# FFN input transposes moved from TensorE to DMA transposes on the sync queue, and the tail's PSUM ring widened from six banks to eight

A Trainium2 kernel in raw Bass for eight cores, reviewed for correctness before it was run.

## The reference

~~~python
import numpy as np
import jax
import jax.numpy as jnp
def _softmax(x, axis=-1):
    return jax.nn.softmax(x, axis=axis)
def _gelu(x):
    return jax.nn.gelu(x, approximate=True)
def _silu(x):
    return jax.nn.silu(x)
def _sigmoid(x):
    return jax.nn.sigmoid(x)
def _layernorm(x, axis=-1, eps=1e-5):
    m = jnp.mean(x, axis=axis, keepdims=True)
    v = jnp.var(x, axis=axis, keepdims=True)
    return (x - m) / jnp.sqrt(v + eps)
def _scatter_add(tgt, idx, src, axis=0):
    return tgt.at[idx].add(src)
def _segment_sum(src, seg, n):
    return jax.ops.segment_sum(src, seg, n)
kernel_name = 'mk_sandwich_d1_jaxref_2048_fb4429'
def setup_inputs(seed: int = 0):
    np.random.seed(seed)
    _w = jnp.asarray
    def _L0_attn_setup():
        import jax, jax.numpy as jnp
        import numpy as np
        DIM = 2048
        HEADS = 32
        WINDOW = 8
        B = 4
        N = 197
        def _local_mask(w, n):
            i = jnp.arange(n)[:, None]
            j = jnp.arange(n)[None, :]
            d = jnp.abs(i - j).astype(jnp.float32)
            in_win = (j >= i - w) & (j < i + w)
            return jnp.where(in_win, (w - d / 2.0) / w, 0.0)
        key = jax.random.key(seed)
        k1, k2, k3, k4 = jax.random.split(key, 4)
        x = jax.random.normal(k1, (B, N, DIM), dtype=jnp.float32)
        qkv_w = jax.random.normal(k2, (3 * DIM, DIM), dtype=jnp.float32) * 0.02
        proj_w = jax.random.normal(k3, (DIM, DIM), dtype=jnp.float32) * 0.02
        proj_b = jax.random.normal(k4, (DIM,), dtype=jnp.float32) * 0.02
        return {'x': x, 'qkv_w': qkv_w, 'proj_w': proj_w, 'proj_b': proj_b}
    _L0_attn_in = _L0_attn_setup()
    def _L0_ffn_setup():
        import jax, jax.numpy as jnp
        import numpy as np
        D_IN = 2048
        D_OUT = 2048
        EPS = 1e-05
        key = jax.random.key(seed)
        k_x, k_w = jax.random.split(key)
        x = jax.random.normal(k_x, (8, 2048, D_IN), dtype=jnp.float32)
        weight = jax.random.normal(k_w, (D_OUT, D_IN), dtype=jnp.float32)
        gamma = jnp.ones((D_OUT,), dtype=jnp.float32)
        beta = jnp.zeros((D_OUT,), dtype=jnp.float32)
        ln_weight = jnp.ones((D_IN,), dtype=jnp.float32)
        ln_bias = jnp.zeros((D_IN,), dtype=jnp.float32)
        return {'x': x, 'weight': weight, 'gamma': gamma, 'beta': beta, 'ln_weight': ln_weight, 'ln_bias': ln_bias}
    _L0_ffn_in = _L0_ffn_setup()
    _d = {
        "L0_attn_x": _L0_attn_in["x"],
        "L0_attn_qkv_w": _L0_attn_in["qkv_w"],
        "L0_attn_proj_w": _L0_attn_in["proj_w"],
        "L0_attn_proj_b": _L0_attn_in["proj_b"],
        "L0_ffn_weight": _L0_ffn_in["weight"],
        "L0_ffn_gamma": _L0_ffn_in["gamma"],
        "L0_ffn_beta": _L0_ffn_in["beta"],
        "L0_ffn_ln_weight": _L0_ffn_in["ln_weight"],
        "L0_ffn_ln_bias": _L0_ffn_in["ln_bias"],
    }
    _x0 = _d["L0_attn_x"]
    _d["L0_attn_x"] = jax.random.normal(jax.random.fold_in(jax.random.key(seed), 1), (1, 8192, 2048), dtype=_x0.dtype)
    del _x0
    return _d
def reference(L0_attn_x, L0_attn_qkv_w, L0_attn_proj_w, L0_attn_proj_b, L0_ffn_weight, L0_ffn_gamma, L0_ffn_beta, L0_ffn_ln_weight, L0_ffn_ln_bias):
    def _L0_attn_ref(x, qkv_w, proj_w, proj_b):
        import jax, jax.numpy as jnp
        import numpy as np
        DIM = 2048
        HEADS = 32
        WINDOW = 8
        B = 4
        N = 197
        def _local_mask(w, n):
            i = jnp.arange(n)[:, None]
            j = jnp.arange(n)[None, :]
            d = jnp.abs(i - j).astype(jnp.float32)
            in_win = (j >= i - w) & (j < i + w)
            return jnp.where(in_win, (w - d / 2.0) / w, 0.0)
        Bb, Nn, C = x.shape
        H = HEADS
        hd = C // H
        scale = hd ** (-0.5)
        qkv = (x @ qkv_w.T).reshape(Bb, Nn, 3, H, hd).transpose(2, 0, 3, 1, 4)
        q, k, v = (qkv[0], qkv[1], qkv[2])
        attn = jnp.einsum('bhnd,bhmd->bhnm', q, k) * scale
        m = _local_mask(WINDOW, Nn)
        attn = jnp.where(m != 0.0, attn * m, -jnp.inf)
        attn = jax.nn.softmax(attn, axis=-1)
        out = jnp.einsum('bhnm,bhmd->bhnd', attn, v)
        out = out.transpose(0, 2, 1, 3).reshape(Bb, Nn, C)
        return out @ proj_w.T + proj_b
    def _L0_ffn_ref(x, weight, gamma, beta, ln_weight, ln_bias):
        import jax, jax.numpy as jnp
        import numpy as np
        D_IN = 2048
        D_OUT = 2048
        EPS = 1e-05
        mean = jnp.mean(x, axis=-1, keepdims=True)
        var = jnp.mean(jnp.square(x - mean), axis=-1, keepdims=True)
        xn = (x - mean) * jax.lax.rsqrt(var + EPS) * ln_weight + ln_bias
        quant_w = jnp.sign(weight)
        scale = jnp.max(jnp.abs(weight))
        out = jnp.einsum('bsk,ok->bso', xn, quant_w)
        return out * scale * gamma + beta
    x = L0_attn_x
    x = x + _layernorm(_L0_attn_ref(_layernorm(x, axis=-1), L0_attn_qkv_w, L0_attn_proj_w, L0_attn_proj_b), axis=-1)
    x = x + _layernorm(_L0_ffn_ref(_layernorm(x, axis=-1), L0_ffn_weight, L0_ffn_gamma, L0_ffn_beta, L0_ffn_ln_weight, L0_ffn_ln_bias), axis=-1)
    return x
~~~

## The kernel before

This version passed the check below.

Parts that the change does not touch are left out, as marked.

~~~python
import numpy as np
import ml_dtypes
import concourse.bass as bass
import concourse.mybir as mybir
from concourse.bass_utils import run_bass_kernel_spmd
F32 = mybir.dt.float32
BF16 = mybir.dt.bfloat16
FP8 = mybir.dt.float8e4
U8 = mybir.dt.uint8
AF = mybir.ActivationFunctionType
ALU = mybir.AluOpType
AX = mybir.AxisListType
D = 2048
HD = 64
NCORES = 8
OWN = 1024
HALO = 8
NT = 8
TOK = OWN + 2 * HALO
KWIN = 144
KG = 347
SW = NT * KWIN
PSTEP = 5 * 128
NEG = -1.0e30
EPS = 1e-5
SEQ = 8192
NB = 512
HALFW = 8 * NB
FULLW = 16 * NB
VROW = 8 * 128
V_ITEMS = ([(0, vt) for vt in range(8)] + [(0, 8)] + [(1, vt) for vt in range(8)]
           + [(2, vt) for vt in range(8)] + [(2, 8)] + [(3, vt) for vt in range(8)])
STEPS = 64
LAG_S = 3
LAG_T = LAG_S + 3
QUERIES = 2 * KWIN
ACT_APPLIES = (0, 5, 7)
LEAD = 1
FFN0 = 1 + NT - LEAD
SLOTS = FFN0 + NT
NBANK = 6
HS = 1024
ATT_STRIPS = 27
class Count:
    def __init__(self, nc, name):
        self.sem = nc.alloc_semaphore(name)
        self.n = 0
    def on(self, inst):
        self.n += 1
        inst.then_inc(self.sem, 1)
        return self.n
def build_program():
    nc = bass.Bass("TRN2", target_bir_lowering=False)
    x_hbm = nc.dram_tensor("x_shard", [OWN + 2 * HALO, D], F32, kind="ExternalInput").ap()
    qk_strips = nc.dram_tensor("qk_strips", [32, 128, 16, 128], F32, kind="ExternalInput").ap()
    v_w = nc.dram_tensor("v_w", [4, 128, FULLW], F32, kind="ExternalInput").ap()
    proj_wt = nc.dram_tensor("proj_wt", [4, 128, FULLW], F32, kind="ExternalInput").ap()
    ffn_wt = nc.dram_tensor("ffn_wt", [D, D], F32, kind="ExternalInput").ap()
    bias_bc = nc.dram_tensor("bias_bc", [3, 128, D], F32, kind="ExternalInput").ap()
    lnwb_bc = nc.dram_tensor("lnwb_bc", [2, 128, D], BF16, kind="ExternalInput").ap()
    masks = nc.dram_tensor("masks", [2, 128, SW], BF16, kind="ExternalInput").ap()
    ident_in = nc.dram_tensor("ident", [128, 128], BF16, kind="ExternalInput").ap()
    y_hbm = nc.dram_tensor("y_scratch", [OWN, D], F32, kind="Internal").ap()
    sc_scr = nc.dram_tensor("sc_scr", [1], F32, kind="Internal").ap()
    out_hbm = nc.dram_tensor("out", [OWN, D], F32, kind="ExternalOutput").ap()
    def sem(name):
        return nc.alloc_semaphore(name)
# ... lines 68 to 76 left out
    nc.alloc_sbuf_tensor("arena", [128, at_f + size_f - nc.sbuf_base], U8)
# ... lines 78 to 103 left out
    VTOK = place("VTOK", 16 * VROW, BF16, at_v)
# ... lines 105 to 111 left out
    QT = place("QT", 2 * OWN, BF16, at_f + 51840)
# ... lines 113 to 124 left out
    gam = place("gam", D, F32, at_wp)
    bet = place("bet", D, F32, at_wp + 8192)
    fbuf = place("fbuf", 3 * D, F32, at_wp + 16384)
    ybuf = place("ybuf", 2 * D, F32, at_wp + 40960)
    attnT3 = attnT[:].rearrange("p (k c) -> p k c", c=OWN)
    lnT3 = lnT[:].rearrange("p (k c) -> p k c", c=TOK)
    VTOK4 = VTOK[:].rearrange("p (h t c) -> p h t c", t=8, c=128)
    Vt4 = Vt[:].rearrange("p (h s c) -> p h s c", s=4, c=128)
    banks = [nc.alloc_psum_tensor(f"bank{i}", [128, NB], F32) for i in range(8)]
    vbanks = banks[0:4]
    tpx = [banks[4][:].bitcast(BF16), banks[5][:].bitcast(BF16)]
    qkbanks = banks[0:3]
    sbanks = banks[3:5]
    tbank = banks[5][:].bitcast(BF16)
    obank = banks[6]
    mbanks = [banks[7], banks[2], banks[0], banks[1], banks[3], banks[4]]
    tpe = [banks[5][:].bitcast(BF16), banks[6][:].bitcast(BF16)]
    ident_in_sem = sem("ident_in")
    consts = sem("consts")
    var_ready = sem("x_var_ready")
    padded = sem("padded")
    x_in = [sem(f"x_in{u}") for u in range(9)]
    rstd_ready = sem("x_rstd_ready")
    applied_v = sem("x_applied_v")
    applied_s = sem("x_applied_s")
    half_tx = sem("x_half_transposed")
    tx_v = sem("x_evacuated_v")
    tx_s = sem("x_evacuated_s")
    vq_in = [sem(f"v_w_quarter_in{i}") for i in range(4)]
    vw_in = [sem(f"v_w_in{ng}") for ng in range(1, 4)]
    tile_mm = sem("v_tile_mm")
    v_evv = sem("v_evacuated_v")
# ... lines 157 to 160 left out
    def xs(u):
        slot = (u - 1) % 5
        if u == 0:
            return xhalo[:]
        return xbuf[:, slot * D:(slot + 1) * D] if slot < 3 else (xbuf3 if slot == 3 else xbuf4)[:]
    def x_rows(u):
        return 2 * HALO if u == 0 else 128
    def x_applied(u):
        count = len([i for i in range(u + 1) if (i in ACT_APPLIES) == (u in ACT_APPLIES)])
        return (applied_s if u in ACT_APPLIES else applied_v), count
    def ls(u):
        return lnbf[:, u % 2 * D:(u % 2 + 1) * D]
    def mvc(u, i, n=1):
        return mv[:, 4 * u + i:4 * u + i + n]
    def x_evac(u, half):
        src = tpx[half].rearrange("p (k c) -> p k c", c=128)
        parts = [(0, 0, 8), (8, 8 + OWN, 8)] if u == 0 else [(0, 8 + 128 * (u - 1), 128)]
        return [(lnT3[:, half * 8:(half + 1) * 8, do:do + wd], src[:, :, so:so + wd]) for so, do, wd in parts]
# ... lines 179 to 241 left out
    def rtotal(g):
        return soft[:, (g % 4) * 12 + 8:(g % 4) * 12 + 12]
    def done_groups(G, half):
        return [n for n in range(5 * STEPS // 4) if step(G) and (16 * n + 15) // 10 == 2 * G + half]
    def o_out(g, h2):
# ... lines 247 to 256 left out
    def att_strip(G):
        kc, odd = divmod(G - 11, 4)
        i = 2 * kc + odd // 2
        return i if kc >= 0 and odd % 2 == 0 and i < ATT_STRIPS else None
    lead = [("p", t_, ng) for t_, ng in ((0, 0), (0, 1), (1, 0), (1, 1), (2, 0), (2, 1), (0, 2), (0, 3))]
    rest = [("p", t_, ng) for t_ in range(LEAD, NT) for ng in range(4) if ("p", t_, ng) not in lead]
    ffn = [("f", t_, ng) for t_ in range(NT) for ng in range(4)]
    order = lead + rest + ffn
# ... lines 265 to 269 left out
    gb_in = [sem("gam_in"), sem("bet_in")]
    bank_mm = sem("t_bank_mm")
    evacd = sem("t_evacd")
    xre_in = sem("t_xre_in")
    a_sq = sem("t_a_sq")
    a_var = sem("t_a_var")
    a_rstd = sem("t_a_rstd")
    y_var = sem("t_y_var")
    y_rstd = sem("t_y_rstd")
    f_var = sem("t_f_var")
    f_rstd = sem("t_f_rstd")
    y_made = sem("t_y_made")
    y_out = sem("t_y_out")
    y_sq = sem("t_y_sq")
    xn_made = sem("t_xn_made")
    half_tr = sem("t_half_transposed")
    tev_v = sem("t_tr_evac_v")
    tev_s = sem("t_tr_evac_s")
    col_max = sem("t_col_max")
    all_max = sem("t_all_max")
    max_out = sem("t_max_out")
    max_in = sem("t_max_in")
    y_in = [sem("t_y_in0"), sem("t_y_in1")]
    f_made = sem("t_f_made")
    last_made = sem("t_last_made")
    last_sq = sem("t_last_sq")
    last_y = sem("t_last_y")
    last_mean = sem("t_last_mean")
    last_centred = sem("t_last_centred")
    last_out = sem("t_last_out")
    f_sq = sem("t_f_sq")
    f_bias = sem("t_f_bias")
    f_normed = sem("t_f_normed")
    out_made = sem("t_out_made")
    out_done = [sem(f"t_out_done{i}") for i in range(3)]
    v_own = Count(nc, "v_own")
    s_own = Count(nc, "s_own")
    def sc(t_, i, n=1):
        return tst[:, t_ * 16 + i:t_ * 16 + i + n]
    def at(t_):
        return abuf[:, (t_ % 3) * D:(t_ % 3 + 1) * D]
    def xb(t_):
        return xnb[:, (t_ % 2) * D:(t_ % 2 + 1) * D]
    def ft(t_):
        return fbuf[:, (t_ % 3) * D:(t_ % 3 + 1) * D]
    def yt(t_):
        return ybuf[:, (t_ % 2) * D:(t_ % 2 + 1) * D]
    def bank(i):
        return mbanks[i % NBANK][:]
    def halfT(t_, half):
        return (attnT3[:, half * 8:(half + 1) * 8, 128 * t_:128 * t_ + 128],
                tpe[half].rearrange("p (k c) -> p k c", c=128))
    def block(ap, ng):
        return ap[:, ng * NB:(ng + 1) * NB]
    def tail_strips(s):
        return range(ATT_STRIPS + 3 * (s - 1), min(32, ATT_STRIPS + 3 * s)) if s >= 1 else range(0)
    def job(j):
        return 0 <= j < NT
    def turned(s):
        return s - 3 if job(s - 3) else None
    with nc.Block() as blk:
        @blk.sync
        def _(q):
            q.dma_start(out=xhalo[0:8, :], in_=x_hbm[0:8, :]).then_inc(x_in[0], 16)
            q.dma_start(out=xhalo[8:16, :], in_=x_hbm[OWN + HALO:OWN + 2 * HALO, :]).then_inc(x_in[0], 16)
            q.dma_start(out=ident[:], in_=ident_in).then_inc(ident_in_sem, 16)
            q.wait_ge(*x_applied(7))
            q.wait_ge(*x_applied(8))
            q.dma_start(out=maskm[:], in_=masks[0]).then_inc(mask_in[0], 16)
            q.dma_start(out=maskb[:], in_=masks[1]).then_inc(mask_in[1], 16)
            q.dma_start(out=projb[:], in_=bias_bc[0]).then_inc(projb_in, 16)
            for i in range(32):
                if i >= 2:
                    q.wait_ge(signed, i - 1)
                    q.wait_ge(amaxed, i - 1)
                q.dma_start(out=fw_slot(i), in_=fw_strip(i)).then_inc(fw_in[i % 2], 16)
            q.wait_ge(all_max, 1)
            q.dma_start(out=sc_scr[None, :], in_=srow[:]).then_inc(max_out, 16)
            q.wait_ge(max_out, 16)
            q.dma_start(out=scalev[:], in_=sc_scr[None, :].to_broadcast((128, 1))).then_inc(max_in, 16)
            q.wait_ge(bank_mm, gidx[("p", NT - 1, 3)] + 1)
            q.dma_start(out=gam[:], in_=bias_bc[1]).then_inc(gb_in[0], 16)
            q.dma_start(out=bet[:], in_=bias_bc[2]).then_inc(gb_in[1], 16)
            for t_ in range(NT):
                q.wait_ge(y_out, 16 * (t_ + 1))
                if t_ >= 2:
                    q.wait_ge(out_made, t_ - 1)
                q.dma_start(out=yt(t_), in_=y_hbm[128 * t_:128 * t_ + 128, :]).then_inc(y_in[t_ % 2], 16)
            for ng in range(4):
                q.wait_ge(out_made, NT + ng)
                q.dma_start(out=block(out_hbm[OWN - 128:OWN, :], ng), in_=block(ft(NT - 1), ng)).then_inc(last_out, 16)
            q.wait_ge(last_out, 64)
        @blk.gpsimd
        def _(g_):
            def load_x(u):
                if u >= 6:
                    g_.wait_ge(*x_applied(u - 5))
                g_.dma_start(out=xs(u), in_=x_hbm[HALO + 128 * (u - 1):HALO + 128 * u, :]).then_inc(x_in[u], 16)
            def load_quarter(i):
                c0 = i * 4 * NB
                g_.dma_start(out=vwbf[:, c0:c0 + 4 * NB], in_=v_w[0][:, c0:c0 + 4 * NB]).then_inc(vq_in[i], 16)
            def load_v(ng):
                g_.dma_start(out=vwbf[:, (ng % 2) * FULLW:(ng % 2 + 1) * FULLW], in_=v_w[ng]
# ... lines 373 to 420 left out
            for G in range(STEPS + LAG_T):
# ... lines 422 to 424 left out
                if G == STEPS:
                    g_.wait_ge(group_mm, 5 * STEPS // 4)
                    load_proj(2)
                    load_proj(3)
# ... lines 429 to 431 left out
                if step(r_):
# ... lines 433 to 437 left out
                    g_.tensor_mul(pu(r_), ts3(r_)[:, :, 0:128],
                                  rtotal(r_)[:, :, None].broadcast_to([128, 4, 128])).then_inc(normed, 1)
                if step(g):
                    bias(g, 0)
                    bias(g, 1)
            for s_ in range(1, SLOTS + 1):
# ... lines 444 to 447 left out
                if job(j):
                    g_.wait_ge(y_made, j + 1)
                    if j:
                        g_.wait_ge(y_out, 16 * j)
                    g_.dma_start(out=y_hbm[128 * j:128 * j + 128, :], in_=at(j)).then_inc(y_out, 16)
                    if j + 1 < NT:
                        g_.dma_start(out=xre[:], in_=x_hbm[HALO + 128 * (j + 1):HALO + 128 * (j + 2), :]
                                     ).then_inc(xre_in, 16)
                u = s_ - FFN0 - 1
                if 0 <= u < NT - 1:
                    g_.wait_ge(out_made, u + 1)
                    g_.dma_start(out=out_hbm[128 * u:128 * u + 128, :], in_=ft(u)).then_inc(out_done[u % 3], 16)
            for i in range(3):
                g_.wait_ge(out_done[i], 16 * len(range(i, NT - 1, 3)))
        @blk.tensor
        def _(t):
            def x_transposes(u):
                t.wait_ge(*x_applied(u))
                rows = x_rows(u)
                for half in range(2):
                    if u:
                        t.wait_ge(tx_v if half == 0 else tx_s, u)
                    for k8 in range(8):
                        kc = half * 8 + k8
                        last = t.transpose(tpx[half][:, k8 * 128:k8 * 128 + rows],
                                           ls(u)[0:rows, kc * 128:(kc + 1) * 128], ident[0:rows, 0:rows])
                    last.then_inc(half_tx, 1)
            def v_bank_free(n):
                if n >= 4:
# ... lines 477 to 479 left out
            def v_tile(n, k0, k1):
# ... lines 481 to 493 left out
                if k1 == 16:
                    last.then_inc(tile_mm, 1)
            def v_halos(n):
                ng = V_ITEMS[n][0]
# ... lines 498 to 501 left out
                for k8 in range(8):
                    for q in range(4):
                        kc = q // 2 * 8 + k8
                        last = t.matmul(vbanks[n % 4][32 * q:32 * q + 2 * HALO, :],
                                        lnT[:, kc * TOK + OWN:kc * TOK + OWN + 2 * HALO],
                                        vwbf[:, (q % 2) * FULLW + kc * NB:(q % 2) * FULLW + (kc + 1) * NB],
                                        start=(k8 == 0), stop=(k8 == 7))
                last.then_inc(tile_mm, 1)
            def qk(n0, n1):
                for n in range(n0, n1):
# ... lines 512 to 530 left out
                    if kc == 15:
                        last.then_inc(group_mm, 1)
            def scores(g, i):
                ph, b = g // 4, 2 * (g % 4) + i
# ... lines 535 to 543 left out
            def transposes(g):
                t.wait_ge(normed, g + 1)
                if g:
                    t.wait_ge(p_ev, g)
                for u in range(4):
                    t.transpose(tbank[:, u * 128:u * 128 + 128], pu(g)[:, u, :], ident[:])
                last = t.transpose(tbank[:, 512:640], p_ends(g), rolled[:])
                last.then_inc(p_tr, 1)
            def values(g):
                ph = g // 4
                t.wait_ge(p_ev, g + 1)
                if g == 0:
                    t.wait_ge(vt_made, 56)
                else:
                    t.wait_ge(o_evv, g)
                    t.wait_ge(o_evs, g)
                for i in range(2):
                    t.matmul(obank[:, i * 256:i * 256 + 256], VTOK4[:, ph, 2 * (g % 4) + i, :],
                             pt(g)[:, i * 256:i * 256 + 256], start=(i == 0), stop=False)
                last = t.matmul(obank[:].rearrange("p (u c) -> p u c", c=128)[:, :, 112:128], Vt4[:, ph, g % 4, :],
                                ptail[:, (g % 2) * 64:(g % 2) * 64 + 64], start=False, stop=True)
                last.then_inc(o_mm, 1)
            def tail_mm(i, k0, k1):
                stage, t_, ng = order[i]
                for kc in range(k0, k1):
                    if i < 4 and kc in (0, 14, 15):
                        t.wait_ge(o_evv, 4 * max(kc + 1, 14))
                        t.wait_ge(o_evs, 4 * max(kc + 1, 14))
                    if kc == 0:
                        if stage == "p" and t_ < 3:
                            t.wait_ge(wp_in[ng], 16)
                        if i >= NBANK:
                            t.wait_ge(evacd, i - NBANK + 1)
                        elif i == 1 or i == 3:
                            t.wait_ge(k_evv, 45 + k_through[i + 1])
                            t.wait_ge(k_evs, 45 + k_through[i + 1])
                        elif i == 2:
                            t.wait_ge(q_ev, 32)
                        elif i >= 4:
                            t.wait_ge(masked, 2 * STEPS + i - 5)
                    rhs = (Wp[:, (ng * 16 + kc) * NB:(ng * 16 + kc + 1) * NB] if stage == "p"
                           else Wf[:, kc * 2 * VROW + ng * NB:kc * 2 * VROW + (ng + 1) * NB])
                    last = t.matmul(bank(i), attnT[:, kc * OWN + 128 * t_:kc * OWN + 128 * t_ + 128], rhs,
                                    start=(kc == 0), stop=(kc == 15))
                if k1 == 16:
                    last.then_inc(bank_mm, 1)
            t.wait_ge(ident_in_sem, 16)
            x_transposes(0)
            x_transposes(1)
            x_transposes(2)
            v_part(0, 0)
            x_transposes(3)
            v_part(1, 0)
            v_part(0, 1)
            v_part(1, 1)
            v_part(2, 0)
# ... lines 600 to 628 left out
            for n in range(8, len(V_ITEMS)):
                if V_ITEMS[n][1] == 8:
                    v_halos(n)
                else:
                    v_tile(n, 0, 16)
            t.wait_ge(padded, 4)
            for G in range(STEPS + LAG_T):
                g, h = G - LAG_S, G - LAG_T
                def between(part):
                    if step(G):
                        qk(20 * G + 5 * part, 20 * G + 5 * part + 5)
                    else:
                        p = 4 * (G - STEPS) + part
                        for i, kc in early[p * 56 // (4 * LAG_T):(p + 1) * 56 // (4 * LAG_T)]:
                            tail_mm(i, kc, kc + 1)
# ... lines 644 to 649 left out
                between(2)
                if step(g):
                    scores(g, 1)
                between(3)
                if step(h):
                    values(h)
            for i in range(4):
                tail_mm(i, 14, 16)
            for i in range(4, len(lead)):
                tail_mm(i, 0, 16)
            for s_ in range(1, SLOTS):
                stage, t_ = ("p", s_ - 1 + LEAD) if s_ < FFN0 else ("f", s_ - FFN0)
                if s_ == FFN0:
                    t.wait_ge(signed, 32)
                if stage == "f":
                    t.wait_ge(tev_v, t_ + 1)
                    t.wait_ge(tev_s, t_ + 1)
                for ng in range(4):
                    if gidx[(stage, t_, ng)] >= len(lead):
                        tail_mm(gidx[(stage, t_, ng)], 0, 16)
                    j = turned(s_)
                    if ng == 0 and j is not None:
                        t.wait_ge(xn_made, j + 1)
                        for half in range(2):
                            if j:
                                t.wait_ge(tev_v if half == 0 else tev_s, j)
                            for k8 in range(8):
                                kc = half * 8 + k8
                                last = t.transpose(tpe[half][:, k8 * 128:(k8 + 1) * 128],
                                                   xb(j)[:, kc * 128:(kc + 1) * 128], ident[:])
                            last.then_inc(half_tr, 1)
        @blk.scalar
        def _(s):
            def x_copy(u):
                s.wait_ge(half_tx, 2 * u + 2)
                for dst, src in x_evac(u, 1):
                    last = s.copy(dst, src)
                last.then_inc(tx_s, 1)
            def v_copy(n):
                s.wait_ge(tile_mm, n + 1)
                if V_ITEMS[n][1] == 8:
                    if n > 8:
                        s.wait_ge(*v_evacuated(8))
                    for i in range(2):
                        s.copy(vhal[32 * i:32 * i + 2 * HALO, :],
                               vbanks[n % 4][64 + 32 * i:64 + 32 * i + 2 * HALO, :]).then_inc(v_half, 1)
                    return
                dst, src = v_evac(n)
                s.copy(dst, src).then_inc(v_evs, 1)
            def k_copy(gg):
                ph, gi = divmod(gg, 5)
                is_k, c0, wd = groups[gi]
                if is_k:
                    s.wait_ge(group_mm, gg + 1)
                    if ph >= 2:
                        s.wait_ge(score_mm, 8 * (ph - 1))
                    s.copy(ktz(ph)[64:128, 1, c0:c0 + wd], qkbanks[gg % 3][64:128, 0:wd]).then_inc(k_evs, 1)
            def sign(i):
                if i < ATT_STRIPS:
                    s.wait_ge(o_mm, 4 * (i // 2 + 1))
                s.wait_ge(fw_in[i % 2], 16 * (i // 2 + 1))
                s.activation(fw_sign(i), fw_slot(i), AF.Sign, saturate=False).then_inc(signed, 1)
            def rstd(dst, src, n, ready, eps, scale=1.0):
                s.wait_ge(ready, n)
                s.wait_ge(s_own.sem, s_own.on(s.activation(dst, src, AF.Ln, bias=eps[:], scale=scale)))
                return s.activation(dst, dst, AF.Exp, scale=-0.5)
            def x_rstd(u):
# ... lines 717 to 756 left out
            for G in range(STEPS + LAG_T + 1):
                m, h, o = G - LAG_S - 1, G - LAG_T, G - LAG_T - 1
                if step(h):
# ... lines 760 to 763 left out
                    for i in range(2):
                        last = s.copy(pt_end(h, i), tbank[64 * i:64 * i + 64, 512:528][:, None, :].broadcast_to([64, 2, 16]))
                    last.then_inc(p_ev, 1)
                if step(o):
                    s.wait_ge(o_mm, o + 1)
                    dst, src = o_out(o, 1)
                    s.copy(dst, src).then_inc(o_evs, 1)
                for gg in done_groups(G - 1, 1):
                    k_copy(gg)
                if step(m):
                    s.wait_ge(maxed, m + 1)
                    for u in range(4):
                        last = s.activation(ts3(m)[:, u, :], ts3(m)[:, u, :], AF.Exp, bias=neg_max(m)[:, u:u + 1],
                                            accum_out=total(m)[:, u:u + 1])
                    last.then_inc(exped, 1)
                for gg in done_groups(G, 0):
                    k_copy(gg)
                if att_strip(G) is not None:
                    sign(att_strip(G))
            for s_ in range(1, SLOTS + 1):
# ... lines 784 to 792 left out
                if 0 <= u < NT - 1:
                    s.wait_ge(f_made, u + 1)
                    if job(j):
                        s.wait_ge(a_sq, j + 1)
                    elif j == NT:
                        s.wait_ge(y_sq, NT)
                    else:
                        s.wait_ge(f_sq, u)
                    s.activation(junk[:], ft(u), AF.Square, accum_out=sc(u, 14)).then_inc(f_sq, 1)
                if job(j):
                    rstd(sc(j, 7), sc(j, 6), j + 1, a_var, epsv).then_inc(a_rstd, 1)
                if 0 <= u < NT - 1:
# ... lines 805 to 807 left out
                if u == NT - 2:
                    s.wait_ge(f_sq, NT - 1)
                    for ng in range(4):
                        if ng == 3:
                            s.wait_ge(y_in[(NT - 1) % 2], 16 * ((NT - 1) // 2 + 1))
                            s.activation(yt(NT - 1), yt(NT - 1), AF.Identity, bias=sc(NT - 1, 8), scale=-1.0
                                         ).then_inc(last_y, 1)
                        s.wait_ge(last_made, ng + 1)
                        s.activation(block(junk, ng), block(ft(NT - 1), ng), AF.Square,
                                     accum_out=fin[:, 4 + ng:5 + ng]).then_inc(last_sq, 1)
                if u == NT - 1:
                    s.wait_ge(last_sq, 4)
                    s.wait_ge(f_var, NT)
                    s.wait_ge(s_own.sem, s_own.on(s.activation(fin[:, 11:12], fin[:, 7:8], AF.Ln, bias=fin[:, 12:13],
                                                              scale=1.0 / D)))
                    s.activation(fin[:, 11:12], fin[:, 11:12], AF.Exp, scale=-0.5).then_inc(f_rstd, 1)
                    s.wait_ge(last_mean, 1)
                    for ng in (2, 3):
                        s.activation(block(ft(u), ng), block(ft(u), ng), AF.Identity,
                                     bias=fin[:, 13:14]).then_inc(last_centred, 1)
                if turned(s_) is not None:
                    s.wait_ge(half_tr, 2 * turned(s_) + 2)
                    dst, src = halfT(turned(s_), 1)
                    s.copy(dst, src).then_inc(tev_s, 1)
                if job(j):
                    s.wait_ge(y_made, j + 1)
                    s.wait_ge(a_sq, j + 1)
                    if job(u):
                        s.wait_ge(f_sq, u + 1)
                    s.activation(junk[:], at(j), AF.Square, accum_out=sc(j, 10)).then_inc(y_sq, 1)
                    rstd(sc(j, 12), sc(j, 12), j + 1, y_var, eps2, 1.0 + EPS).then_inc(y_rstd, 1)
        @blk.vector
        def _(v):
            def then(inst):
                v.wait_ge(v_own.sem, v_own.on(inst))
            def x_stats(u):
                rows = x_rows(u)
                v.wait_ge(x_in[u], 32 if u == 0 else 16)
                for c in range(4):
                    done = v_own.on(v.bn_stats(bnst[0:rows, 24 * u + 6 * c:24 * u + 6 * c + 6],
                                               xs(u)[:, c * NB:(c + 1) * NB]))
                v.wait_ge(v_own.sem, done)
                if u not in ACT_APPLIES:
                    v.bn_aggr(mvc(u, 0, 2)[0:rows], bnst[0:rows, 24 * u:24 * u + 24]).then_inc(var_ready, 1)
                    return
                then(v.bn_aggr(mvc(u, 0, 2)[0:rows], bnst[0:rows, 24 * u:24 * u + 24]))
                v.tensor_scalar(mvc(u, 0)[0:rows], mvc(u, 0)[0:rows], -1.0, None, ALU.mult).then_inc(var_ready, 1)
            def x_apply(u):
                if u >= 2:
                    v.wait_ge(half_tx, 2 * (u - 2) + 2)
                v.wait_ge(rstd_ready, len([i for i in range(u + 1) if i not in ACT_APPLIES]))
                v.tensor_scalar(ls(u), xs(u), mvc(u, 0), mvc(u, 2), ALU.subtract, ALU.mult).then_inc(applied_v, 1)
            def x_copy(u):
                v.wait_ge(half_tx, 2 * u + 1)
                for dst, src in x_evac(u, 0):
                    last = v.tensor_copy(dst, src)
                last.then_inc(tx_v, 1)
            def v_copy(n):
                ng, vt = V_ITEMS[n]
                v.wait_ge(tile_mm, n + 1)
                if vt == 8:
                    v.wait_ge(vt_clear, 1)
                    for i in range(2):
                        v.wait_ge(v_half, 2 * (n // 16) + i + 1)
                        rows = slice(32 * i, 32 * i + 2 * HALO)
                        for h2 in range(2):
                            cols = slice(64 * h2, 64 * h2 + 64)
                            last = v.tensor_add(v_end(ng + i, 7, h2),
                                                vbanks[n % 4][rows, :].rearrange("p (h c) -> p h c", c=128)[:, :, cols],
                                                vhal[rows, :].rearrange("p (h c) -> p h c", c=128)[:, :, cols])
                    last.then_inc(v_evv, 1)
                    return
                dst, src = v_evac(n)
                v.tensor_copy(dst, src).then_inc(v_evv, 1)
            def mask(g, i):
                if i == 0 and g >= 3:
# ... lines 884 to 932 left out
            v.tensor_copy(rolled[:, 0:16], ident[:, 112:128])
            v.tensor_copy(rolled[:, 16:128], ident[:, 0:112]).then_inc(padded, 1)
            v_copy(6)
            v.memset(KTz[:], 0.0).then_inc(padded, 1)
# ... lines 937 to 943 left out
            for G in range(STEPS + LAG_T + 1):
# ... lines 945 to 950 left out
                if step(h):
                    v.wait_ge(o_mm, h + 1)
                    dst, src = o_out(h, 0)
                    v.tensor_copy(dst, src).then_inc(o_evv, 1)
                if step(g):
                    mask(g, 0)
# ... lines 957 to 978 left out
            def stats_of(total_, squares, mean, var, sq_sem, n, var_sem):
                then(v.tensor_scalar(mean, total_, 1.0 / D, None, ALU.mult))
                then(v.tensor_mul(total_, mean, mean))
                v.wait_ge(sq_sem, n)
# ... lines 983 to 988 left out
            for s_ in range(1, SLOTS + 1):
                j, c, u, p = s_ - 1, s_ - 2, s_ - FFN0, s_ - FFN0 - 1
                def take(ng):
                    if s_ < FFN0:
                        if ng == 0 and s_ >= 3:
                            v.wait_ge(y_out, 16 * (s_ - 2))
                        if ("p", s_, ng) not in lead:
                            evac(s_, ng)
                    elif s_ < SLOTS:
                        evac_ffn(u, ng)
                    if u == NT - 1:
                        v.wait_ge(evacd, gidx[("f", u, ng)] + 1)
                        v.scalar_tensor_tensor(block(ft(u), ng), block(ft(u), ng), 1.0, block(bet, ng), ALU.mult, ALU.add,
                                               accum_out=fin[:, ng:ng + 1]).then_inc(last_made, 1)
                if s_ == 3:
                    v.wait_ge(amaxed, 32)
                    v.reduce_max(colmax[:], amaxc[:, 0:32], axis=AX.X).then_inc(col_max, 1)
                if job(c):
                    v.wait_ge(y_sq, c + 1)
                    then(v.scalar_tensor_tensor(ymid[:], at(c), sc(c, 11), lnw[:], ALU.subtract, ALU.mult))
                    v.wait_ge(y_rstd, c + 1)
                    if c >= 2:
                        v.wait_ge(half_tr, 2 * (c - 2) + 2)
                    v.scalar_tensor_tensor(xb(c), ymid[:], sc(c, 12), lnb[:], ALU.mult, ALU.add).then_inc(xn_made, 1)
                if s_ == FFN0:
                    v.wait_ge(max_in, 16)
                    v.wait_ge(gb_in[0], 16)
                    then(v.tensor_scalar(gam[:], gam[:], scalev[:], None, ALU.mult))
                    v.wait_ge(gb_in[1], 16)
                if job(j):
                    v.wait_ge(evacd, gidx[("p", j, 3)] + 1)
                    then(v.reduce_sum(sc(j, 9), sc(j, 0, 4), axis=AX.X))
                    stats_of(sc(j, 9), sc(j, 4), sc(j, 5), sc(j, 6), a_sq, j + 1, a_var)
                for i in tail_strips(s_):
                    amax(i)
                take(0)
                if p == NT - 1:
                    v.wait_ge(last_made, 4)
# ... lines 1027 to 1034 left out
                    v.scalar_tensor_tensor(fin[:, 12:13], fin[:, 9:10], -1.0 / (D * D), fin[:, 10:11],
                                           ALU.mult, ALU.add).then_inc(f_var, 1)
                    v.tensor_scalar(fin[:, 13:14], fin[:, 8:9], -1.0 / D, None, ALU.mult).then_inc(last_mean, 1)
                    v.wait_ge(last_mean, 1)
                    v.wait_ge(last_sq, 4)
                    for ng in (0, 1):
                        centred = v_own.on(v.tensor_scalar(block(ft(p), ng), block(ft(p), ng), fin[:, 13:14], None, ALU.add))
                    v.wait_ge(v_own.sem, centred)
                    v.wait_ge(f_rstd, NT)
                    v.wait_ge(last_y, 1)
                    for ng in range(4):
                        if ng >= 2:
                            v.wait_ge(last_centred, ng - 1)
                        v.scalar_tensor_tensor(block(ft(p), ng), block(ft(p), ng), fin[:, 11:12], block(yt(p), ng),
                                               ALU.mult, ALU.subtract).then_inc(out_made, 1)
                    continue
                if job(p):
                    v.wait_ge(f_made, p + 1)
                    stats_of(sc(p, 13), sc(p, 14), sc(p, 15), sc(p, 14), f_sq, p + 1, f_var)
                if job(j):
                    v.wait_ge(a_rstd, j + 1)
                    v.tensor_mul(sc(j, 8), sc(j, 5), sc(j, 7))
                    v.wait_ge(xre_in, 16 * (j + 1))
                    v.wait_ge(a_sq, j + 1)
                    v.scalar_tensor_tensor(at(j), at(j), sc(j, 7), xre[:], ALU.mult, ALU.add,
                                           accum_out=sc(j, 9)).then_inc(y_made, 1)
                if job(p):
                    v.wait_ge(f_rstd, p + 1)
                    then(v.tensor_mul(sc(p, 15), sc(p, 15), sc(p, 14)))
                    v.tensor_scalar(sc(p, 15), sc(p, 15), sc(p, 8), -1.0, ALU.add, ALU.mult).then_inc(f_bias, 1)
                if turned(s_) is not None:
                    v.wait_ge(half_tr, 2 * turned(s_) + 1)
                    dst, src = halfT(turned(s_), 0)
                    v.tensor_copy(dst, src).then_inc(tev_v, 1)
                take(1)
                take(2)
                if job(j):
                    v.wait_ge(y_made, j + 1)
                    stats_of(sc(j, 9), sc(j, 10), sc(j, 11), sc(j, 12), y_sq, j + 1, y_var)
                if job(p):
                    v.wait_ge(y_in[p % 2], 16 * (p // 2 + 1))
                    v.wait_ge(f_normed, p + 1)
                    v.tensor_add(ft(p), ft(p), yt(p)).then_inc(out_made, 1)
                take(3)
                if 0 <= u < NT - 1:
                    v.wait_ge(evacd, gidx[("f", u, 3)] + 1)
                    v.scalar_tensor_tensor(ft(u), ft(u), 1.0, bet[:], ALU.mult, ALU.add,
                                           accum_out=sc(u, 13)).then_inc(f_made, 1)
    return nc
_NC_CACHE = {}
# ... lines 1085 to 1149 left out
~~~

## The change

The change takes the transposes of the normalised FFN input off TensorE, and their evacuation copies off VectorE and ScalarE. Each tile `xb(j)` is now turned by one DMA transpose straight into its columns of `attnT`, counted on the new semaphore `xn_tr`. The two PSUM banks that held transpose results join `mbanks`, so `NBANK` becomes 8 and TensorE can run further ahead of evacuation. The sync queue's order is rearranged so that each turn is issued early enough for its FFN tile, and `yt` loads are interleaved with the last turns.

~~~diff
--- before.py
+++ after.py
@@ -37,9 +37,9 @@
 ACT_APPLIES = (0, 5, 7)
 LEAD = 1
 FFN0 = 1 + NT - LEAD
 SLOTS = FFN0 + NT
-NBANK = 6
+NBANK = 8
 HS = 1024
 ATT_STRIPS = 27
 class Count:
     def __init__(self, nc, name):
@@ -136,10 +136,9 @@
     qkbanks = banks[0:3]
     sbanks = banks[3:5]
     tbank = banks[5][:].bitcast(BF16)
     obank = banks[6]
-    mbanks = [banks[7], banks[2], banks[0], banks[1], banks[3], banks[4]]
-    tpe = [banks[5][:].bitcast(BF16), banks[6][:].bitcast(BF16)]
+    mbanks = [banks[7], banks[2], banks[0], banks[1], banks[3], banks[4], banks[5], banks[6]]
     ident_in_sem = sem("ident_in")
     consts = sem("consts")
     var_ready = sem("x_var_ready")
     padded = sem("padded")
@@ -281,11 +280,9 @@
     y_made = sem("t_y_made")
     y_out = sem("t_y_out")
     y_sq = sem("t_y_sq")
     xn_made = sem("t_xn_made")
-    half_tr = sem("t_half_transposed")
-    tev_v = sem("t_tr_evac_v")
-    tev_s = sem("t_tr_evac_s")
+    xn_tr = sem("t_xn_transposed")
     col_max = sem("t_col_max")
     all_max = sem("t_all_max")
     max_out = sem("t_max_out")
     max_in = sem("t_max_in")
@@ -315,19 +312,14 @@
     def yt(t_):
         return ybuf[:, (t_ % 2) * D:(t_ % 2 + 1) * D]
     def bank(i):
         return mbanks[i % NBANK][:]
-    def halfT(t_, half):
-        return (attnT3[:, half * 8:(half + 1) * 8, 128 * t_:128 * t_ + 128],
-                tpe[half].rearrange("p (k c) -> p k c", c=128))
     def block(ap, ng):
         return ap[:, ng * NB:(ng + 1) * NB]
     def tail_strips(s):
         return range(ATT_STRIPS + 3 * (s - 1), min(32, ATT_STRIPS + 3 * s)) if s >= 1 else range(0)
     def job(j):
         return 0 <= j < NT
-    def turned(s):
-        return s - 3 if job(s - 3) else None
     with nc.Block() as blk:
         @blk.sync
         def _(q):
             q.dma_start(out=xhalo[0:8, :], in_=x_hbm[0:8, :]).then_inc(x_in[0], 16)
@@ -342,20 +334,33 @@
                 if i >= 2:
                     q.wait_ge(signed, i - 1)
                     q.wait_ge(amaxed, i - 1)
                 q.dma_start(out=fw_slot(i), in_=fw_strip(i)).then_inc(fw_in[i % 2], 16)
+            def turn(j):
+                q.wait_ge(xn_made, j + 1)
+                q.dma_start_transpose(out=attnT3[:, :, 128 * j:128 * j + 128], in_=xb(j)).then_inc(xn_tr, 16)
+            def load_y(t_):
+                q.wait_ge(y_out, 16 * (t_ + 1))
+                if t_ >= 2:
+                    q.wait_ge(out_made, t_ - 1)
+                q.dma_start(out=yt(t_), in_=y_hbm[128 * t_:128 * t_ + 128, :]).then_inc(y_in[t_ % 2], 16)
+            turn(0)
+            turn(1)
             q.wait_ge(all_max, 1)
             q.dma_start(out=sc_scr[None, :], in_=srow[:]).then_inc(max_out, 16)
             q.wait_ge(max_out, 16)
             q.dma_start(out=scalev[:], in_=sc_scr[None, :].to_broadcast((128, 1))).then_inc(max_in, 16)
+            for j in range(2, 6):
+                turn(j)
             q.wait_ge(bank_mm, gidx[("p", NT - 1, 3)] + 1)
             q.dma_start(out=gam[:], in_=bias_bc[1]).then_inc(gb_in[0], 16)
             q.dma_start(out=bet[:], in_=bias_bc[2]).then_inc(gb_in[1], 16)
-            for t_ in range(NT):
-                q.wait_ge(y_out, 16 * (t_ + 1))
-                if t_ >= 2:
-                    q.wait_ge(out_made, t_ - 1)
-                q.dma_start(out=yt(t_), in_=y_hbm[128 * t_:128 * t_ + 128, :]).then_inc(y_in[t_ % 2], 16)
+            load_y(0)
+            load_y(1)
+            turn(6)
+            turn(7)
+            for t_ in range(2, NT):
+                load_y(t_)
             for ng in range(4):
                 q.wait_ge(out_made, NT + ng)
                 q.dma_start(out=block(out_hbm[OWN - 128:OWN, :], ng), in_=block(ft(NT - 1), ng)).then_inc(last_out, 16)
             q.wait_ge(last_out, 64)
@@ -578,10 +583,15 @@
                             t.wait_ge(k_evv, 45 + k_through[i + 1])
                             t.wait_ge(k_evs, 45 + k_through[i + 1])
                         elif i == 2:
                             t.wait_ge(q_ev, 32)
-                        elif i >= 4:
+                        elif i == 7:
+                            t.wait_ge(o_evv, STEPS)
+                            t.wait_ge(o_evs, STEPS)
+                        elif i == 4 or i == 5:
                             t.wait_ge(masked, 2 * STEPS + i - 5)
+                        elif i == 6:
+                            t.wait_ge(p_ev, STEPS)
                     rhs = (Wp[:, (ng * 16 + kc) * NB:(ng * 16 + kc + 1) * NB] if stage == "p"
                            else Wf[:, kc * 2 * VROW + ng * NB:kc * 2 * VROW + (ng + 1) * NB])
                     last = t.matmul(bank(i), attnT[:, kc * OWN + 128 * t_:kc * OWN + 128 * t_ + 128], rhs,
                                     start=(kc == 0), stop=(kc == 15))
@@ -661,24 +671,12 @@
                 stage, t_ = ("p", s_ - 1 + LEAD) if s_ < FFN0 else ("f", s_ - FFN0)
                 if s_ == FFN0:
                     t.wait_ge(signed, 32)
                 if stage == "f":
-                    t.wait_ge(tev_v, t_ + 1)
-                    t.wait_ge(tev_s, t_ + 1)
+                    t.wait_ge(xn_tr, 16 * (t_ + 1))
                 for ng in range(4):
                     if gidx[(stage, t_, ng)] >= len(lead):
                         tail_mm(gidx[(stage, t_, ng)], 0, 16)
-                    j = turned(s_)
-                    if ng == 0 and j is not None:
-                        t.wait_ge(xn_made, j + 1)
-                        for half in range(2):
-                            if j:
-                                t.wait_ge(tev_v if half == 0 else tev_s, j)
-                            for k8 in range(8):
-                                kc = half * 8 + k8
-                                last = t.transpose(tpe[half][:, k8 * 128:(k8 + 1) * 128],
-                                                   xb(j)[:, kc * 128:(kc + 1) * 128], ident[:])
-                            last.then_inc(half_tr, 1)
         @blk.scalar
         def _(s):
             def x_copy(u):
                 s.wait_ge(half_tx, 2 * u + 2)
@@ -824,12 +822,8 @@
                     s.wait_ge(last_mean, 1)
                     for ng in (2, 3):
                         s.activation(block(ft(u), ng), block(ft(u), ng), AF.Identity,
                                      bias=fin[:, 13:14]).then_inc(last_centred, 1)
-                if turned(s_) is not None:
-                    s.wait_ge(half_tr, 2 * turned(s_) + 2)
-                    dst, src = halfT(turned(s_), 1)
-                    s.copy(dst, src).then_inc(tev_s, 1)
                 if job(j):
                     s.wait_ge(y_made, j + 1)
                     s.wait_ge(a_sq, j + 1)
                     if job(u):
@@ -1007,9 +1001,9 @@
                     v.wait_ge(y_sq, c + 1)
                     then(v.scalar_tensor_tensor(ymid[:], at(c), sc(c, 11), lnw[:], ALU.subtract, ALU.mult))
                     v.wait_ge(y_rstd, c + 1)
                     if c >= 2:
-                        v.wait_ge(half_tr, 2 * (c - 2) + 2)
+                        v.wait_ge(xn_tr, 16 * (c - 1))
                     v.scalar_tensor_tensor(xb(c), ymid[:], sc(c, 12), lnb[:], ALU.mult, ALU.add).then_inc(xn_made, 1)
                 if s_ == FFN0:
                     v.wait_ge(max_in, 16)
                     v.wait_ge(gb_in[0], 16)
@@ -1061,12 +1055,8 @@
                 if job(p):
                     v.wait_ge(f_rstd, p + 1)
                     then(v.tensor_mul(sc(p, 15), sc(p, 15), sc(p, 14)))
                     v.tensor_scalar(sc(p, 15), sc(p, 15), sc(p, 8), -1.0, ALU.add, ALU.mult).then_inc(f_bias, 1)
-                if turned(s_) is not None:
-                    v.wait_ge(half_tr, 2 * turned(s_) + 1)
-                    dst, src = halfT(turned(s_), 0)
-                    v.tensor_copy(dst, src).then_inc(tev_v, 1)
                 take(1)
                 take(2)
                 if job(j):
                     v.wait_ge(y_made, j + 1)
~~~

## The check

The check is the build for the chip, then a run in the instruction-level simulator with its race detector on. The run must end, and the outputs must be finite and agree with the reference within bounds. The ways it can end:

A. it passes
B. a data race: two accesses to the same memory (SBUF, PSUM or DRAM) that nothing orders, a PSUM bank conflict among them
C. a semaphore race: a wait that different increments can meet, or an increment or clear that is not ordered with a wait and can change what the wait sees
D. deadlock or hang: instructions wait on each other for ever, whether the build finds the cycle, the simulator stops, or the run times out
E. NaN or inf turns up in an output or on the way
F. wrong values: finite, but they differ from the reference by more than the check allows
G. a read of memory that was never written or still holds another tile's data, or an access out of bounds
H. the build refuses the kernel: no space, an operand or instruction that the hardware rules do not allow, or a check of the builder such as low-precision accumulation
I. the chip stops the program with an error

## The review, before the run

**`xn_tr`: increments against waits (least trusted).** All eight transposes increment one semaphore: `dma_start_transpose(...).then_inc(xn_tr, 16)`. It is awaited at partial counts, by VectorE in `v.wait_ge(xn_tr, 16 * (c - 1))` and by TensorE in `t.wait_ge(xn_tr, 16 * (t_ + 1))`. Those waits name one particular transfer only if the next transfer cannot start before the previous one has finished.

- `turn(j)` waits only for `xn_made >= j + 1`.
- `turn(0)` is issued after VectorE's slot 2 and `turn(1)` after slot 3. For `c` = 0 and 1 VectorE takes no `xn_tr` wait, and nothing on the sync queue sits between the two turns. Both may be in flight together.
- VectorE at `c == 2` waits for 16. Part of `turn(0)`'s sixteen and part of `turn(1)`'s can make that count. `xb(2)` would then overwrite the slot `turn(0)` is still reading.
- The pattern repeats. `turn(3)` follows `xn_made >= 4`, whose writer waited for 32, which covers turns 0 and 1 only. `turn(2)` may be open while `turn(3)` counts, and the wait for 48 is ambiguous.
- TensorE's wait for 16 before `("f", 0, 0)` is likewise not tied to `turn(0)`.

The Trainium skill's page on DMA says up to sixteen engines each post their own +1, and that completion is not FIFO per issuing engine. It asks for one semaphore per in-flight slot.

The rest of the kernel keeps that rule. `fw_in[i % 2]` and `y_in[t_ % 2]` alternate on this same queue, and `gb_in` has two semaphores for two adjacent loads. The `y_out` stores share one, but gpsimd first executes `g_.wait_ge(y_out, 16 * j)`. `last_out` is shared and awaited only at its total of 64. The new turns have neither protection.

**`attnT` columns.** The projection reads tile `j` before its accumulators are evacuated, y is made and `xn_made` rises. The DMA overwrite is therefore ordered after those reads. Safe.

**New banks.** `i == 6` uses `banks[5]` and waits for `p_ev` at `STEPS`, the semaphore attention's `transposes` already used to reuse `tbank`. `i == 7` uses `banks[6]` and waits for both `o_evv` and `o_evs` at `STEPS`. Groups 4 and 5 keep their `masked` counts of 127 and 128. From `i == 8` the wait is `evacd >= i - 7`, which is the evacuation of group `i - 8`. Safe, given evacuation in `order`.

**Deadlock.** The last strip load needs 30 signs and 30 maxima, reached in slot 1, so `turn(0)` is not blocked. VectorE needs turns 0 to 5 at slots 4 to 9. Each waits for an `xn_made` from two slots earlier. Turns 2 to 5 also stand behind `all_max`, whose producer is not shown but follows `col_max` in slot 3. `gam` comes after `turn(5)`, whose `xn_made` of 6 is made in slot 7, before VectorE wants `gb_in` in slot 8. `load_y(0)` and `load_y(1)` precede turns 6 and 7. `load_y(2)` is needed only in slot 11, and `turn(7)` is ready from slot 9. No cycle found.

**Wp overlays.** `gam`, `bet` and the `yt` loads still follow the `bank_mm` wait for the last projection group. Safe.

**Transpose rules and layout.** The transfer is issued from SP, from a 128-partition tile to SBUF, and all transposes are on one stream. `xb` must be BF16 to match the old `tpe` transposes. The column offset of `256 * j` bytes keeps 32-byte alignment if the base has it. The output shape [128, 16, 128] against an input of [128, 2048] must mean `out[p, k, c] = in[c, 128k + p]`. The builder may refuse that form or order it otherwise, and the shown code cannot settle this.

**Numerics.** The transpose only moves BF16 values. No new rounding.

Chances: A 14%, B 8%, C 57%, D 2%, E 1%, F 4%, G 1%, H 12%, I 1%.

Forecast: C

## The result

The version failed with a semaphore race.

~~~text
SemaphoreRace: DVE (I-8460) waits for semaphore $181 t_xn_transposed >= 16, which can be met by SP (I-196) (incremented it to 16) and also by SP (I-198) (incremented it to 32): on hardware the wait may pass after either.
~~~

## The repair

A later version passed the same check. Against the failing version:

~~~diff
--- before.py
+++ after.py
@@ -275,19 +275,19 @@
     a_rstd = sem("t_a_rstd")
     y_var = sem("t_y_var")
     y_rstd = sem("t_y_rstd")
     f_var = sem("t_f_var")
     f_rstd = sem("t_f_rstd")
     y_made = sem("t_y_made")
     y_out = sem("t_y_out")
     y_sq = sem("t_y_sq")
     xn_made = sem("t_xn_made")
-    xn_tr = sem("t_xn_transposed")
+    xn_tr = [sem(f"t_xn_transposed{j}") for j in range(NT)]
     col_max = sem("t_col_max")
     all_max = sem("t_all_max")
     max_out = sem("t_max_out")
     max_in = sem("t_max_in")
     y_in = [sem("t_y_in0"), sem("t_y_in1")]
     f_made = sem("t_f_made")
     last_made = sem("t_last_made")
     last_sq = sem("t_last_sq")
     last_y = sem("t_last_y")
@@ -331,19 +331,19 @@
             q.dma_start(out=maskb[:], in_=masks[1]).then_inc(mask_in[1], 16)
             q.dma_start(out=projb[:], in_=bias_bc[0]).then_inc(projb_in, 16)
             for i in range(32):
                 if i >= 2:
                     q.wait_ge(signed, i - 1)
                     q.wait_ge(amaxed, i - 1)
                 q.dma_start(out=fw_slot(i), in_=fw_strip(i)).then_inc(fw_in[i % 2], 16)
             def turn(j):
                 q.wait_ge(xn_made, j + 1)
-                q.dma_start_transpose(out=attnT3[:, :, 128 * j:128 * j + 128], in_=xb(j)).then_inc(xn_tr, 16)
+                q.dma_start_transpose(out=attnT3[:, :, 128 * j:128 * j + 128], in_=xb(j)).then_inc(xn_tr[j], 16)
             def load_y(t_):
                 q.wait_ge(y_out, 16 * (t_ + 1))
                 if t_ >= 2:
                     q.wait_ge(out_made, t_ - 1)
                 q.dma_start(out=yt(t_), in_=y_hbm[128 * t_:128 * t_ + 128, :]).then_inc(y_in[t_ % 2], 16)
             turn(0)
             turn(1)
             q.wait_ge(all_max, 1)
             q.dma_start(out=sc_scr[None, :], in_=srow[:]).then_inc(max_out, 16)
@@ -666,19 +666,19 @@
             for i in range(4):
                 tail_mm(i, 14, 16)
             for i in range(4, len(lead)):
                 tail_mm(i, 0, 16)
             for s_ in range(1, SLOTS):
                 stage, t_ = ("p", s_ - 1 + LEAD) if s_ < FFN0 else ("f", s_ - FFN0)
                 if s_ == FFN0:
                     t.wait_ge(signed, 32)
                 if stage == "f":
-                    t.wait_ge(xn_tr, 16 * (t_ + 1))
+                    t.wait_ge(xn_tr[t_], 16)
                 for ng in range(4):
                     if gidx[(stage, t_, ng)] >= len(lead):
                         tail_mm(gidx[(stage, t_, ng)], 0, 16)
         @blk.scalar
         def _(s):
             def x_copy(u):
                 s.wait_ge(half_tx, 2 * u + 2)
                 for dst, src in x_evac(u, 1):
                     last = s.copy(dst, src)
@@ -996,19 +996,19 @@
                                                accum_out=fin[:, ng:ng + 1]).then_inc(last_made, 1)
                 if s_ == 3:
                     v.wait_ge(amaxed, 32)
                     v.reduce_max(colmax[:], amaxc[:, 0:32], axis=AX.X).then_inc(col_max, 1)
                 if job(c):
                     v.wait_ge(y_sq, c + 1)
                     then(v.scalar_tensor_tensor(ymid[:], at(c), sc(c, 11), lnw[:], ALU.subtract, ALU.mult))
                     v.wait_ge(y_rstd, c + 1)
                     if c >= 2:
-                        v.wait_ge(xn_tr, 16 * (c - 1))
+                        v.wait_ge(xn_tr[c - 2], 16)
                     v.scalar_tensor_tensor(xb(c), ymid[:], sc(c, 12), lnb[:], ALU.mult, ALU.add).then_inc(xn_made, 1)
                 if s_ == FFN0:
                     v.wait_ge(max_in, 16)
                     v.wait_ge(gb_in[0], 16)
                     then(v.tensor_scalar(gam[:], gam[:], scalev[:], None, ALU.mult))
                     v.wait_ge(gb_in[1], 16)
                 if job(j):
                     v.wait_ge(evacd, gidx[("p", j, 3)] + 1)
                     then(v.reduce_sum(sc(j, 9), sc(j, 0, 4), axis=AX.X))
~~~

## Why

**The fault.** All eight transposes count on one semaphore: `q.dma_start_transpose(out=attnT3[:, :, 128 * j:128 * j + 128], in_=xb(j)).then_inc(xn_tr, 16)`. Two engines wait for partial totals of it as if each total named one transfer. VectorE executes `v.wait_ge(xn_tr, 16 * (c - 1))`, and TensorE executes `t.wait_ge(xn_tr, 16 * (t_ + 1))`.

**The message counted out.** VectorE's only wait on `xn_tr` has the value 16 * (c - 1) and runs for c >= 2. A value of 16 therefore means c = 2, which is s_ = 4. Only `turn` increments the semaphore. The first two calls are `turn(0)` and `turn(1)`, each one wait followed by one DMA. That fits I-196 bringing the count to 16 and I-198 bringing it to 32.

**Why both can meet the wait.**

1. At s_ = 2 (c = 0) VectorE makes `xn_made` 1, and the sync queue may issue `turn(0)`.
2. At s_ = 3 (c = 1) VectorE makes `xn_made` 2 without any `xn_tr` wait, because of `if c >= 2:`. The sync queue may issue `turn(1)`.
3. `turn(1)` waits only for `xn_made`. Neither wait says that `turn(0)` has finished, so both transfers may be in flight.
4. At s_ = 4 VectorE waits for 16. That wait is meant to protect slot 0 of `xnb`, which `xb(0)` and `xb(2)` share. `turn(1)`'s increments can help to meet it while `turn(0)` still reads the slot.

The later waits have the same form. `turn(2)` needs `xn_made` 3, which follows VectorE's wait for 16, so `turn(1)` may still be open when `turn(2)` counts and the wait for 32 is ambiguous too. TensorE's waits for 16, 32 and 48 likewise name no transfer. The tool printed only the first case, so these others are read from the code and not run separately.

**The repair.** It declares one semaphore per tile: `xn_tr = [sem(f"t_xn_transposed{j}") for j in range(NT)]`. Each receives a single increment of 16 from `turn(j)`. VectorE waits with `v.wait_ge(xn_tr[c - 2], 16)` and TensorE with `t.wait_ge(xn_tr[t_], 16)`. Only the named transfer can now meet each wait, and its full count means that it has landed. VectorE's wait really does protect the `xnb` slot, and TensorE's wait really does protect the `attnT` columns. This is a cure and not a silencing of the check.

The declaration, the increment and the two waits belong together. No other line changed. The transpose's operands, the eight-bank ring, the new waits for groups 6 and 7 and the sync queue's order stood unchanged in the version that passed.

**What is not settled.** Eight semaphores may be more than needed. `turn(j + 2)` waits for `xn_made` j + 3, which VectorE raises only after its wait on `turn(j)`. A pair indexed by `j % 2`, with targets of `16 * (j // 2 + 1)`, would by that argument also be unambiguous (not run). The evidence also does not show whether, in the simulated run, the two transfers overlapped in time. The message says only that nothing forbids the wait to pass after either.

## On a chip

Yes, it could do harm: VectorE could overwrite `xb(0)` with `xb(2)` while `turn(0)` still reads it, or TensorE could multiply by `attnT` columns not yet replaced, giving wrong values with no error. This rests on the Trainium skill's page on DMA, which reports stale data on trn2 when two DMAs in flight shared a semaphore. How often the overlap would occur in this kernel is not shown.

## The review in hindsight

The forecast was right, and the deciding step was to ask what stops `turn(1)` from counting before `turn(0)` is done. The review found that `turn(j)` waits only for `xn_made`, that c = 0 and 1 take no `xn_tr` wait, and that VectorE at `c == 2` waits for 16. That is the wait and the pair of increments which the tool names. Comparing with `fw_in[i % 2]` and with the `y_out` stores, which are serialised by `y_out` waits, showed what was missing.

One sentence needs care: "nothing on the sync queue sits between the two turns" is true of the two calls, but the wait for `xn_made >= 2` inside `turn(1)` sits between the two transfers; what matters is that it says nothing of `turn(0)`'s completion. The review also went from the wait for 16 straight to the one for 48, though the wait for 32 is ambiguous too.

The 12% given to a build refusal is answered by the repaired version, which kept the transpose and its operands and passed.

## What to carry to other kernels

When engine work that finishes in order is replaced by DMAs, check again every wait that used a running count of it. For each partial target, find the line that keeps the next transfer from starting until the previous one has landed; a wait on the producer of the next transfer's input is not such a line unless that producer first waited, unambiguously, for the previous transfer, itself or through an engine that has waited for it. If there is none, give each transfer that may be in flight its own semaphore, and move the increment and every waiter to it together. Where a semaphore stays shared, check that it is awaited only at its full total, or that each issue first waits for the full count of the one before, itself or through an engine that has waited for that count.
